# A change to a kernel

A Trainium2 kernel in raw Bass. Each change is traced through the code before it is run; then its result is given, and at the end why.

## The inputs

The reference program's inputs, by name, type and shape:

~~~text
x: float32 [8, 256, 32, 32]
L0_conv_ln_g: float32 [12, 256]
L0_conv_ln_b: float32 [12, 256]
L0_conv_proj_w: float32 [12, 256, 256]
L0_conv_proj_b: float32 [12, 256]
L0_conv_convf_w: float32 [12, 256, 256]
L0_conv_convf_b: float32 [12, 256]
L0_conv_convb_w: float32 [12, 256, 256]
L0_conv_convb_b: float32 [12, 256]
L0_conv_dbc_w: float32 [12, 64, 256]
L0_conv_dtp_w: float32 [12, 256, 32]
L0_conv_dtp_b: float32 [12, 256]
L0_conv_A_log: float32 [12, 256, 16]
L0_conv_D_param: float32 [12, 256]
~~~

## The kernel

This version passes the check below. Lines that stand in the diff are not repeated here, as marked.

~~~python
from contextlib import ExitStack
import concourse.bass as bass
from concourse import mybir
from concourse.alu_op_type import AluOpType as ALU
ACT = mybir.ActivationFunctionType
F32 = mybir.dt.float32
BF16 = mybir.dt.bfloat16
P = 128
HALF = 512
EPS = 1e-5
TABLES = "natural_log_exp_and_others"
def conv_seq_kernel(nc, x, ln_g, ln_b, proj_w, proj_b, convf_w, convf_b, convb_w, convb_b,
                    dbc_w, dtp_w, dtp_b, A_log, D_param, out):
    LAYERS, D = ln_g.shape
    NB, _, HH, WW = x.shape
    T = HH * WW
    DT = D // P
    NH = T // HALF
    RANK = dtp_w.shape[2]
    NS = A_log.shape[2]
    BC = 2 * NS
    DIRS = 2
    GROUPS = DIRS * NS
    TILES = GROUPS * DT
    FILLS = DT * NH
# ... lines 26 to 35 stand in the diff
    RAW_DMAS = 4 + 1 + 1 + N_VEC
    x_d = x.rearrange("b (c p) h w -> b p c (h w)", p=P)
    out_d = out.rearrange("b (c p) h w -> b p c (h w)", p=P)
    with ExitStack() as ctx:
        def sb(name, shape, dt=F32):
            return ctx.enter_context(nc.sbuf_tensor(name, shape, dt))
        def sem(name):
# ... lines 43 to 50 stand in the diff
        delta0 = sb("delta0", [P, DT, T])
        u0 = sb("u0", [P, DT, T])
        parts0 = sb("parts0", [P, T], BF16)
        delta1 = [sb(f"delta1_{s}", [P, DT, T]) for s in range(2)]
        u1 = [sb(f"u1_{s}", [P, DT, T]) for s in range(2)]
        parts1 = [sb(f"parts1_{s}", [P, T], BF16) for s in range(2)]
        a_step = [sb(f"a_step{s}", [P, DT, NS]) for s in range(2)]
        tmp = sb("tmp", [P, DT, T])
        xp = sb("xp", [P, DT, T])
        pre = sb("pre", [P, DT, T])
        xf = sb("xf", [P, DT, T])
        dbc = sb("dbc", [P, T])
        def delta_of(d, s):
            return delta1[s] if d else delta0
        def u_of(d, s):
            return u1[s] if d else u0
        def parts_of(d, s):
            return parts1[s] if d else parts0
        def xs_of(d, s):
            return w[s] if d else xf
        dA = [sb(f"dA{i}", [P, T]) for i in range(NDA)]
        ring = [sb(f"ring{i}", [P, T]) for i in range(NR)]
        c_sb = [sb(f"c{i}", [P, T]) for i in range(NC)]
        raw_w = sb("raw_w", [P, DT, D])
        raw_dbc = sb("raw_dbc", [P, D])
        raw_dtp = sb("raw_dtp", [P, DT, P])
        raw_vec = sb("raw_vec", [P, N_VEC, DT])
        raw_a = sb("raw_a", [P, DT, NS])
        wt = [sb(f"wt{i}", [P, DT, D]) for i in range(3)]
        wt_dbc = sb("wt_dbc", [P, 2 * DT, P])
        vec = sb("vec", [P, N_VEC, DT])
# ... lines 82 to 89 stand in the diff
        raw_loaded = sem("raw_loaded")
        square_loaded = sem("square_loaded")
        vec_copied = sem("vec_copied")
        turned = sem("turned")
        turned_out = sem("turned_out")
        bias_sum = sem("bias_sum")
        bias_ready = sem("bias_ready")
        a_exp = sem("a_exp")
        a_neg = sem("a_neg")
        scaled = sem("scaled")
        x_loaded = sem("x_loaded")
        stored = sem("stored")
        mean_ready = sem("mean_ready")
        centred = sem("centred")
        squared = sem("squared")
        var_ready = sem("var_ready")
        logvar = sem("logvar")
        rstd_ready = sem("rstd_ready")
        normed = sem("normed")
        proj_ready = sem("proj_ready")
        xp_ready = sem("xp_ready")
        conv_ready = sem("conv_ready")
        conv_out = sem("conv_out")
        abs_done = sem("abs_done")
        exp_done = sem("exp_done")
        ln_done = sem("ln_done")
        gate_log = sem("gate_log")
        gate_sig = sem("gate_sig")
        gate_ready = sem("gate_ready")
        xs_ready = sem("xs_ready")
        dbc_ready = sem("dbc_ready")
        dbc_out = sem("dbc_out")
        dtp_ready = sem("dtp_ready")
        dtp_out = sem("dtp_out")
        hi_ready = sem("hi_ready")
        rest_ready = sem("rest_ready")
        mid_ready = sem("mid_ready")
# ... lines 127 to 135 stand in the diff
        da_ready = sem("da_ready")
        v_ready = sem("v_ready")
        h_ready = sem("h_ready")
# ... lines 139 to 146 stand in the diff
        conv_chain = [1, 3]
        delta_chain = [2, 4]
        layers_steps = [(e, h) for h in range(NH) for e in range(DT)]
        def half(h):
            return slice(h * HALF, (h + 1) * HALF)
        def early(it, n):
            return isinstance(it, int) and it < n
        block = ctx.enter_context(nc.Block())
        def run_layers(weights, slots, prepare, begin, tail, load_raw, e, first=FIRST):
            def turn(it, s, more):
                slots(it, s, first, TILES, more > 0)
                if more:
                    slots(it + 1, 1 - s, 0, first, more > 1)
                else:
                    tail(it, s)
            load_raw(0)
            weights(0, 0)
            for k in range(TILES):
                prepare(k, 0, 0)
            begin()
            slots(0, 0, 0, first, True)
            with e.Fori(0, LAYERS - 1) as layer:
                load_raw(layer + 1)
                with e.Fori(0, NB // 2 - 1) as pair:
                    it = layer * NB + pair * 2
                    turn(it, 0, 2)
                    turn(it + 1, 1, 2)
                it = layer * NB + (NB - 2)
                turn(it, 0, 2)
                weights(layer + 1, it + 2)
                turn(it + 1, 1, 2)
            last = (LAYERS - 1) * NB
            with e.Fori(0, NB // 2 - 1) as pair:
                it = pair * 2 + last
                turn(it, 0, 2)
                turn(it + 1, 1, 2)
            turn(last + NB - 2, 0, 1)
            turn(last + NB - 1, 1, 0)
        def nothing(*_):
# ... lines 186 to 211 stand in the diff
            nc.gpsimd.memset(select[:], 0.0).then_inc(consts_clear, 1)
            nc.gpsimd.memset(raw_dtp[:], 0.0).then_inc(consts_ready, 1)
            nc.gpsimd.memset(mean_w[:], 1.0 / D).then_inc(consts_ready, 1)
            nc.gpsimd.memset(eps[:], EPS).then_inc(consts_ready, 1)
            pool.wait_ge(consts_clear, 2)
            nc.gpsimd.affine_select(out=ident[:], in_=ident[:], compare_op=ALU.not_equal, fill=1.0,
                                    base=0, pattern=[[-1, P]], channel_multiplier=1).then_inc(consts_ready, 1)
# ... lines 219 to 225 stand in the diff
            pool.sem_inc(p_ready, SEED)
# ... lines 227 to 233 stand in the diff
                for h in range(NH):
                    if k == 13 + 2 * h:
                        pool.wait_ge(rstd_ready, n * 2 + (h + 1))
                        pool.wait_ge(centred, n * 2 + (h + 1))
                        wh = w[s][:, :, half(h)]
                        nc.gpsimd.tensor_tensor(wh, wh, tmp[:, 0:1, half(h)].to_broadcast([P, DT, HALF]),
                                                ALU.mult).then_inc(normed, 1)
                if k == 24:
                    pool.wait_ge(gate_sig, n + 1)
                    if not early(n, 2):
                        pool.wait_ge(stored, (n - 1) * 16)
# ... lines 245 to 250 stand in the diff
                        nc.gpsimd.tensor_tensor(tmp[:, 0, :], dbc[:], ps[:], ALU.subtract).then_inc(rest_ready, 1)
                    if k == (43, 62)[d]:
                        pool.wait_ge(delta_ready, n * 2 + (d + 1))
                        if d == 0 and not early(n, 1):
# ... lines 255 to 269 stand in the diff
                    product(it, k, s)
                    if k == FIRST - 1 and not early(it, 1):
                        finish(it - 1, 1 - s)
                    if more:
                        prepare(k, it + 1, 1 - s)
            run_layers(nothing, slots, prepare, nothing, finish, nothing, pool)
        @block.scalar
        def _(act):
            nc.scalar.preload_act_table_set(TABLES)
            act.sem_inc(da_ready, SEED)
            act.wait_ge(consts_ready, 5)
            def load_square(j, one):
                wd = (proj_w, convf_w, convb_w)[j]
                act.dma_start(raw_w[:], wd[one].rearrange("o (c p) d -> p (o c) d", p=P)).then_inc(square_loaded, 16)
            def load_raw(layer):
                act.wait_ge(turned_out, layer * 4)
                act.wait_ge(vec_copied, layer)
                act.wait_ge(a_exp, layer)
                one = slice(layer, layer + 1) if isinstance(layer, int) else bass.ds(layer, 1)
                load_square(0, one)
                rows = dbc_w[one].rearrange("o e d -> (o e) d")
                for part in range(3):
                    act.dma_start(raw_dbc[BC * part:BC * (part + 1), :], rows[RANK:RANK + BC, :]).then_inc(raw_loaded, 16)
                act.dma_start(raw_dbc[3 * BC:3 * BC + RANK, :], rows[0:RANK, :]).then_inc(raw_loaded, 16)
                act.dma_start(raw_dtp[:, :, P - RANK:P],
                              dtp_w[one].rearrange("o (c p) r -> p (o c) r", p=P)).then_inc(raw_loaded, 16)
                act.dma_start(raw_a[:], A_log[one].rearrange("o (c p) n -> p (o c) n", p=P)).then_inc(raw_loaded, 16)
                for i, vd in enumerate((ln_g, ln_b, proj_b, convf_b, convb_b, dtp_b, D_param)):
                    act.dma_start(raw_vec[:, i, :], vd[one].rearrange("o (c p) -> p (o c)", p=P),
                                  allow_slow_non_contiguous=True).then_inc(raw_loaded, 16)
            def weights(layer, n):
                act.wait_ge(raw_loaded, (layer + 1) * (16 * RAW_DMAS))
                act.wait_ge(a_ready, n)
                nc.scalar.activation(a_cur[:], raw_a[:], ACT.Exp).then_inc(a_exp, 1)
                one = slice(layer, layer + 1) if isinstance(layer, int) else bass.ds(layer, 1)
                for j in range(4):
                    act.wait_ge(turned, layer * 4 + (j + 1))
# ... lines 307 to 313 stand in the diff
                d, n, c = k // (NS * DT), (k // DT) % NS, k % DT
                if k == 0:
                    act.wait_ge(a_ready, it + 1)
                if k % (TILES // 2) == 0:
                    act.wait_ge(delta_ready, it * 2 + (d + 1))
# ... lines 319 to 329 stand in the diff
                nc.scalar.activation(tmp[:], tmp[:], ACT.Exp, scale=-1.0).then_inc(exp_done, 1)
            def log1p(chain, n):
                act.wait_ge(exp_done, n * CHAINS + (chain + 1))
                nc.scalar.activation(tmp[:], tmp[:], ACT.Ln, bias=1.0).then_inc(ln_done, 1)
            def prepare(k, n, s):
                if k in (12, 14):
                    rstd(n, (k - 12) // 2)
                for h in range(NH):
                    if k == 10 + 2 * h:
                        act.wait_ge(centred, n * 2 + (h + 1))
                        act.wait_ge(delta_ready, n * 2)
                        nc.scalar.activation(pre[:, :, half(h)], w[s][:, :, half(h)], ACT.Square).then_inc(squared, 1)
# ... lines 342 to 348 stand in the diff
                    act.wait_ge(normed, n * 2 + 2)
                    abs_exp(0, n, xp)
                if k == 20:
                    log1p(0, n)
                if k == 23:
                    act.wait_ge(gate_log, n + 1)
                    nc.scalar.activation(tmp[:], tmp[:], ACT.Exp).then_inc(gate_sig, 1)
                for d in range(DIRS):
                    for i, (e, h) in enumerate(layers_steps):
                        if k == (20, 44)[d] + i:
                            act.wait_ge(conv_ready, n * (2 * FILLS) + (d * FILLS + i + 1))
                            if d == 0:
# ... lines 361 to 367 stand in the diff
                        if d == 0:
                            act.wait_ge(gate_ready, n + 1)
                        else:
                            act.wait_ge(delta_ready, n * 2 + 1)
                        abs_exp(conv_chain[d], n, pre)
                    if k == (27, 49)[d]:
                        log1p(conv_chain[d], n)
                    for h in range(NH):
# ... lines 376 to 392 stand in the diff
                            nc.scalar.copy(ps[rows, :], tmp[rows, 0, :]).then_inc(mid_ready, 1)
                    if k == (39, 59)[d]:
                        act.wait_ge(dtp_out, n * (2 * FILLS) + (d + 1) * FILLS)
                        act.wait_ge(parts_ready, n * 2 + (d + 1))
# ... lines 397 to 412 stand in the diff
            run_layers(weights, slots, prepare, nothing, nothing, load_raw, act, FIRST + AHEAD)
        @block.tensor
        def _(pe):
            pe.sem_inc(summed, SEED)
            pe.wait_ge(consts_ready, 5)
            def weights(layer, n):
                pe.wait_ge(raw_loaded, (layer + 1) * (16 * RAW_DMAS))
                pe.wait_ge(dtp_out, n * (2 * FILLS))
# ... lines 421 to 440 stand in the diff
                pe.wait_ge(bias_ready, layer + 1)
            def rep_b(it, g, s):
                d, n = g // NS, g % NS
                pe.wait_ge(parts_ready, it * 2 + (d + 1))
                pe.wait_ge(v_ready, tiles(it, DT * g))
                for h in range(NH):
# ... lines 447 to 462 stand in the diff
                if k == 0:
                    pe.wait_ge(gated, it)
                for h in range(NH):
# ... lines 466 to 522 stand in the diff
                run = run + 1 if (k in fills) == (k - 1 in fills) else 1
                if k in fills and run % 2 == 1:
                    now = min(now + 1, LAG_MOST)
                elif k > LAG0 and k not in fills and run % 2 == 0:
                    now = max(now - 1, LAG_LEAST if k < 57 else LAG0)
                if k >= 60:
                    now = LAG0
                lag.append(now)
            def add_due(it, k):
                for t in range(k - lag[k - 1], k - lag[k] + 1):
                    if t >= 0:
                        add_up(it, t)
                    elif not early(it, 1):
# ... lines 536 to 559 stand in the diff
            dve.sem_inc(h_ready, SEED)
# ... lines 561 to 573 stand in the diff
            def times_b(it, k, s):
                d, c = k // (NS * DT), k % DT
                if k % (TILES // 2) == 0:
                    dve.wait_ge(u_ready, it * 2 + (d + 1))
                dve.wait_ge(b_ready, it * GROUPS + (k // DT + 1))
                dve.wait_ge(summed, tiles(it, k + 1 - NR))
                nc.vector.tensor_tensor(ring[k % NR][:], u_of(d, s)[:, c, :], b_rep[:], ALU.mult).then_inc(v_ready, 1)
            def scan(it, k):
                d = k // (NS * DT)
                dve.wait_ge(v_ready, tiles(it, k + 1))
                dve.wait_ge(da_ready, tiles(it, k + 1))
                a, b = dA[k % NDA][:], ring[k % NR][:]
                if d:
                    a, b = a[:, ::-1], b[:, ::-1]
                nc.vector.tensor_tensor_scan(b, a, b, 0.0, ALU.mult, ALU.add).then_inc(h_ready, 1)
            def finish(it, s):
                dve.wait_ge(summed, tiles(it, TILES))
                nc.vector.tensor_tensor(z[s][:], y[:], z[s][:], ALU.mult).then_inc(gated, 1)
            def prepare(k, n, s):
                for h in range(NH):
                    if k == (8, 10)[h]:
                        dve.wait_ge(mean_ready, n * 2 + (h + 1))
# ... lines 596 to 602 stand in the diff
                    nc.vector.scalar_tensor_tensor(tmp[:], xp[:], 0.0, tmp[:], ALU.min,
                                                   ALU.subtract).then_inc(gate_log, 1)
                for d in range(DIRS):
# ... lines 606 to 612 stand in the diff
                        dve.wait_ge(ln_done, n * CHAINS + (delta_chain[d] + 1))
                        nc.vector.scalar_tensor_tensor(delta_of(d, s)[:], pre[:], 0.0, tmp[:], ALU.max,
                                                       ALU.add).then_inc(delta_ready, 1)
                for d in range(DIRS):
                    if k == (38, 58)[d]:
                        dve.wait_ge(mid_ready, n * 4 + (2 * d + 2))
                        ps, rows = parts_of(d, s), slice(2 * BC, 3 * BC)
                        nc.vector.tensor_tensor(ps[rows, :], tmp[rows, 0, :], ps[rows, :],
# ... lines 621 to 632 stand in the diff
                        times_b(it, g * DT + c, s)
                    for c in range(DT):
                        scan(it, g * DT + c)
                    if g == FINISH and not early(it, 1):
                        finish(it - 1, 1 - s)
                    if more:
                        for c in range(DT):
                            prepare(g * DT + c, it + 1, 1 - s)
            run_layers(weights, slots, prepare, nothing, finish, nothing, dve)
_INS = ['x'] + ['L0_conv_' + n for n in ('ln_g', 'ln_b', 'proj_w', 'proj_b', 'convf_w', 'convf_b', 'convb_w',
                                         'convb_b', 'dbc_w', 'dtp_w', 'dtp_b', 'A_log', 'D_param')]
_OUTS = [((8, 256, 32, 32), 'float32')]
def kernel(**inputs):
    import numpy as _np
    import concourse.bacc as _bacc
    from concourse import mybir as _mybir
    from concourse.bass_utils import run_bass_kernel_spmd as _run
    nc = _bacc.Bacc("TRN2", target_bir_lowering=False, num_devices=1)
    arrays, args = {}, []
    for name in _INS:
        a = _np.ascontiguousarray(inputs[name])
        arrays[f"in_{name}_dram"] = a
        args.append(nc.dram_tensor(f"in_{name}_dram", a.shape, _mybir.dt.from_np(a.dtype), kind="ExternalInput").ap())
    for i, (shape, dtype) in enumerate(_OUTS):
        dt = _mybir.dt.from_np(_np.dtype(dtype))
        args.append(nc.dram_tensor(f"out_{i}_dram", shape, dt, kind="ExternalOutput").ap())
    conv_seq_kernel(nc, *args)
    r = _run(nc, [arrays], core_ids=[0])
    got = tuple(r.results[0][f"out_{i}_dram"] for i in range(len(_OUTS)))
    return got[0]
~~~

## The check

Each version is built for the chip and then run in the instruction-level simulator with its race detector on. The run must end, and the outputs must be finite and agree with the reference within bounds. A version can fail by a data race, a semaphore race, a deadlock, NaN or inf, wrong values, a read of memory that it has not written, or a refusal by the build. The simulator fills memory that was never written with NaN and refuses most reads of bytes that still belong to an earlier tile. The race detector takes semaphore waits and drains, with what follows from them, as order. Queue order serves between TensorE's matmuls and transposes, except in the row-tile case below; on another engine it does not order a compute instruction's write after an earlier compute instruction's read, whatever the distance. It also counts as data races, when nothing orders them, two engines on one PSUM bank and 32-partition quadrant, reads included; two matmuls from different row tiles of one tiling mode into one bank and quadrant; and two Pool instructions in which different Q7 cores both read or both write the same 16 partitions, the cores being counted from each operand's start partition. A wait on an engine's compute instruction covers its earlier compute instructions. Most reads of SBUF or PSUM bytes last written under another tensor's name are refused, padding included.

## Change 1, to the kernel above

~~~diff
--- before.py
+++ after.py
@@ -26,10 +26,9 @@
     assert DT == 2 and NH == 2 and BC == 32 and RANK == 32 and NB % 2 == 0
     NDA, NR, NC = 2, 8, 4
     SEED = 8
-    LAG0, LAG_LEAST, LAG_MOST = 4, 3, 5
+    LAG0, LAG_LEAST, LAG_MOST = 5, 3, 5
     FIRST = 6
     FINISH = 2
-    C_LEAD = 3
     AHEAD = 2
     N_VEC = 7
     G_, B_, PB_, CFB_, CBB_, DTB_, DP_ = range(N_VEC)
@@ -43,8 +42,7 @@
             return ctx.enter_context(nc.semaphore(name))
         y = ctx.enter_context(nc.psum_tensor("y", [P, DT, T], F32))
         b_rep = ctx.enter_context(nc.psum_tensor("b_rep", [P, T], F32))
-        c_rep = ctx.enter_context(nc.psum_tensor("c_rep", [P, HALF], F32))
-        bank = ctx.enter_context(nc.psum_tensor("bank", [P, HALF], F32))
+        bank = [ctx.enter_context(nc.psum_tensor(f"bank{i}", [P, HALF], F32)) for i in range(2)]
         xin = sb("xin", [P, DT, T])
         w = [sb(f"w{s}", [P, DT, T]) for s in range(2)]
         z = [sb(f"z{s}", [P, DT, T]) for s in range(2)]
@@ -82,8 +80,10 @@
         pbias = sb("pbias", [P, DT])
         a_cur = sb("a_cur", [P, DT, NS])
         ident = sb("ident", [P, P])
+        diag_d = sb("diag_d", [P, DT, P])
         mean_w = sb("mean_w", [P, P])
-        select = sb("select", [P, BC, P], BF16)
+        select = sb("select", [P, NS, P], BF16)
+        c_rows = nc.dram_tensor("c_rows", (2, DIRS, NS, T), F32, kind="Internal").ap()
         eps = sb("eps", [P, 1])
         consts_clear = sem("consts_clear")
         consts_ready = sem("consts_ready")
@@ -127,9 +127,9 @@
         parts_ready = sem("parts_ready")
         delta_ready = sem("delta_ready")
         u_ready = sem("u_ready")
-        xsum_ready = sem("xsum_ready")
-        dxz_ready = sem("dxz_ready")
-        w_ready = sem("w_ready")
+        diag_ready = sem("diag_ready")
+        skip_summed = sem("skip_summed")
+        w_loaded = sem("w_loaded")
         a_ready = sem("a_ready")
         gated = sem("gated")
         out_ready = sem("out_ready")
@@ -139,8 +139,8 @@
         p_ready = sem("p_ready")
         summed = sem("summed")
         b_ready = sem("b_ready")
-        c_filled = sem("c_filled")
-        c_ready = sem("c_ready")
+        c_stored = sem("c_stored")
+        c_loaded = [sem(f"c_loaded{i}") for i in range(NC)]
         def tiles(it, k):
             return it * TILES + (SEED + k)
         CHAINS = 5
@@ -186,26 +186,42 @@
             pass
         @block.sync
         def _(sp):
-            def load(src, added, b):
-                sp.wait_ge(w_ready, added)
+            def load_c(it, g, s):
+                sp.wait_ge(p_ready, tiles(it, DT * (g + 1 - NC)))
+                sp.dma_start(c_sb[g % NC][:], c_rows[s, g // NS, g % NS:g % NS + 1, :].to_broadcast([P, T])
+                             ).then_inc(c_loaded[g % NC], 16)
+            def load_x(n, src, b):
+                sp.wait_ge(centred, n * 2)
                 sp.dma_start(xin[:], src[b]).then_inc(x_loaded, 16)
-            def store(finished, s, b):
-                sp.wait_ge(out_ready, finished)
+            def load_w(it, src, s, b):
+                sp.wait_ge(skip_summed, it * (DIRS * DT) + DIRS * DT)
+                sp.dma_start(w[s][:], src[b]).then_inc(w_loaded, 16)
+            def store(it, s, b):
+                sp.wait_ge(out_ready, it + 1)
                 sp.dma_start(out_d[b], z[s][:]).then_inc(stored, 16)
-            load(x_d, 0, 0)
-            load(x_d, 1, 1)
-            for it in range(NB - 2):
-                load(x_d, it + 2, it + 2)
-                store(it + 1, it % 2, it)
-            with sp.Fori(0, (LAYERS - 1)) as layer:
-                it0 = layer * NB + (NB - 2)
-                for k in range(NB):
-                    load(out_d, it0 + (k + 2), k)
-                    store(it0 + (k + 1), k % 2, (NB - 2 + k) % NB)
-            n = LAYERS * NB
-            for it in (n - 2, n - 1):
-                store(it + 1, it % 2, it % NB)
-            sp.wait_ge(stored, 16 * n)
+            def step(it, b, src, next_src, more=True):
+                s = b % 2
+                for g in range(GROUPS):
+                    if early(it, 1) and g % NS == 0:
+                        sp.wait_ge(c_stored, 16 * (g // NS + 1))
+                    load_c(it, g, s)
+                    if g == 3 and more:
+                        load_x(it + 1, next_src, (b + 1) % NB)
+                    if g == 7 and not early(it, 1):
+                        store(it - 1, 1 - s, (b - 1) % NB)
+                    if g == 24:
+                        load_w(it, src, s, b)
+            load_x(0, x_d, 0)
+            for b in range(NB):
+                step(b, b, x_d, x_d if b < NB - 1 else out_d)
+            with sp.Fori(1, LAYERS - 1) as layer:
+                for b in range(NB):
+                    step(layer * NB + b, b, out_d, out_d)
+            last = (LAYERS - 1) * NB
+            for b in range(NB):
+                step(last + b, b, out_d, out_d, b < NB - 1)
+            store(last + NB - 1, 1, NB - 1)
+            sp.wait_ge(stored, 16 * (last + NB))
         @block.gpsimd
         def _(pool):
             nc.gpsimd.memset(ident[:], 0.0).then_inc(consts_clear, 1)
@@ -219,7 +235,7 @@
             for part in range(3):
                 pool.wait_ge(consts_clear, 2 + part)
                 nc.gpsimd.affine_select(out=select[:], in_=select[:], compare_op=ALU.not_equal, fill=1.0,
-                                        base=-BC * part, pattern=[[-1, BC], [0, P]],
+                                        base=-BC * part, pattern=[[-1, NS], [0, P]],
                                         channel_multiplier=1).then_inc(consts_clear, 1)
             pool.wait_ge(consts_clear, 5)
             pool.sem_inc(consts_ready, 1)
@@ -227,7 +243,7 @@
             def product(it, k, s):
                 g = k // DT
                 pool.wait_ge(h_ready, tiles(it, k + 1))
-                pool.wait_ge(c_ready, it * (2 * GROUPS) + (2 * g + 2))
+                pool.wait_ge(c_loaded[g % NC], it * (16 * GROUPS // NC) + (16 * (g // NC) + 16))
                 nc.gpsimd.tensor_tensor(ring[k % NR][:], ring[k % NR][:], c_sb[g % NC][:],
                                         ALU.mult).then_inc(p_ready, 1)
             def prepare(k, n, s):
@@ -245,6 +261,8 @@
                     nc.gpsimd.tensor_tensor(z[s][:], xp[:], tmp[:], ALU.mult).then_inc(gate_ready, 1)
                 for d in range(DIRS):
                     ps = parts_of(d, s)
+                    if k == (45, 63)[d]:
+                        pool.wait_ge(c_stored, n * 32 + (16 * d + 16))
                     if k == (34, 55)[d]:
                         pool.wait_ge(hi_ready, n * 2 + (d + 1))
                         pool.wait_ge(xs_ready, n * 2 + (d + 1))
@@ -255,15 +273,9 @@
                             pool.wait_ge(v_ready, tiles(n - 1, TILES // 2))
                         nc.gpsimd.tensor_tensor(u_of(d, s)[:], delta_of(d, s)[:], xs_of(d, s)[:],
                                                 ALU.mult).then_inc(u_ready, 1)
-                if k == 52:
-                    pool.wait_ge(xs_ready, n * 2 + 2)
-                    nc.gpsimd.tensor_tensor(xf[:], xf[:], w[s][:], ALU.add).then_inc(xsum_ready, 1)
-                if k == 63:
-                    pool.wait_ge(dxz_ready, n * 2 + 2)
-                    pool.wait_ge(u_ready, n * 2 + 2)
-                    nc.gpsimd.tensor_tensor(w[s][:], xf[:], xin[:], ALU.add).then_inc(w_ready, 1)
             def finish(it, s):
                 pool.wait_ge(gated, it + 1)
+                pool.wait_ge(w_loaded, it * 16 + 16)
                 nc.gpsimd.tensor_tensor(z[s][:], z[s][:], w[s][:], ALU.add).then_inc(out_ready, 1)
             def slots(it, s, k0, k1, more):
                 for k in range(k0, k1):
@@ -307,7 +319,7 @@
                     if j < 2:
                         load_square(j + 1, one)
                     dst = wt[j][:].rearrange("p c d -> p (c d)") if j < 3 else wt_dbc[:].rearrange("p c d -> p (c d)")
-                    nc.scalar.copy(dst, bank[:]).then_inc(turned_out, 1)
+                    nc.scalar.copy(dst, bank[j % 2][:]).then_inc(turned_out, 1)
                 act.wait_ge(vec_copied, layer + 1)
                 act.wait_ge(bias_ready, layer + 1)
             def tile_exp(it, k, s):
@@ -319,11 +331,6 @@
                 act.wait_ge(h_ready, tiles(it, k + 1 - NDA))
                 nc.scalar.activation(dA[k % NDA][:], delta_of(d, s)[:, c, :], ACT.Exp,
                                      scale=a_step[s][:, c, n:n + 1]).then_inc(da_ready, 1)
-            def copy_c(it, k):
-                g, h = k // DT, k % DT
-                act.wait_ge(c_filled, it * (2 * GROUPS) + (2 * g + h + 1))
-                act.wait_ge(p_ready, tiles(it, DT * (g + 1 - NC)))
-                nc.scalar.copy(c_sb[g % NC][:, half(h)], c_rep[:]).then_inc(c_ready, 1)
             def abs_exp(chain, n, src):
                 nc.scalar.activation(tmp[:], src[:], ACT.Abs).then_inc(abs_done, 1)
                 act.wait_ge(abs_done, n * CHAINS + (chain + 1))
@@ -342,7 +349,7 @@
                 for i, (e, h) in enumerate(layers_steps):
                     if k == 15 + i:
                         act.wait_ge(proj_ready, n * FILLS + (i + 1))
-                        nc.scalar.activation(xp[:, e, half(h)], bank[:], ACT.Identity,
+                        nc.scalar.activation(xp[:, e, half(h)], bank[i % 2][:], ACT.Identity,
                                              bias=pbias[:, e:e + 1]).then_inc(xp_ready, 1)
                 if k == 19:
                     act.wait_ge(xp_ready, n * FILLS + FILLS)
@@ -361,7 +368,7 @@
                                 act.wait_ge(var_ready, n * 2 + 2)
                             else:
                                 act.wait_ge(delta_ready, n * 2 + 1)
-                            nc.scalar.activation(pre[:, e, half(h)], bank[:], ACT.Identity,
+                            nc.scalar.activation(pre[:, e, half(h)], bank[i % 2][:], ACT.Identity,
                                                  bias=vec[:, CFB_ + d, e:e + 1]).then_inc(conv_out, 1)
                     if k == (26, 48)[d]:
                         act.wait_ge(conv_out, n * (2 * FILLS) + (d + 1) * FILLS)
@@ -376,17 +383,21 @@
                         if k == (30, 52)[d] + h:
                             act.wait_ge(dbc_ready, n * 4 + (2 * d + h + 1))
                             act.wait_ge(parts_ready, n * 2 + d)
-                            nc.scalar.copy(dbc[:, half(h)], bank[:]).then_inc(dbc_out, 1)
+                            act.wait_ge(c_stored, n * 32 + 16 * d)
+                            nc.scalar.copy(dbc[:, half(h)], bank[h][:]).then_inc(dbc_out, 1)
                     for i, (e, h) in enumerate(layers_steps):
                         if k == (32, 54)[d] + i:
                             act.wait_ge(dtp_ready, n * (2 * FILLS) + (d * FILLS + i + 1))
                             act.wait_ge(xs_ready, n * 2 + (d + 1))
-                            nc.scalar.activation(pre[:, e, half(h)], bank[:], ACT.Identity,
+                            nc.scalar.activation(pre[:, e, half(h)], bank[i % 2][:], ACT.Identity,
                                                  bias=vec[:, DTB_, e:e + 1]).then_inc(dtp_out, 1)
                     ps = parts_of(d, s)
                     if k == (33, 54)[d]:
                         act.wait_ge(dbc_out, n * 4 + (2 * d + 2))
                         nc.scalar.copy(ps[:], dbc[:]).then_inc(hi_ready, 1)
+                        if not early(n, 1):
+                            act.wait_ge(p_ready, tiles(n - 1, 0))
+                        act.dma_start(c_rows[s, d], dbc[NS:2 * NS, :]).then_inc(c_stored, 16)
                     if k == (36, 57)[d]:
                         act.wait_ge(rest_ready, n * 2 + (d + 1))
                         for rows in (slice(BC, 2 * BC), slice(2 * BC, 3 * BC)):
@@ -397,16 +408,20 @@
                         abs_exp(delta_chain[d], n, pre)
                     if k == (40, 60)[d]:
                         log1p(delta_chain[d], n)
+                if k == 41:
+                    act.wait_ge(skip_summed, n * (DIRS * DT))
+                    for c in range(DT):
+                        nc.scalar.activation(diag_d[:, c, :], ident[:], ACT.Copy,
+                                             scale=vec[:, DP_, c:c + 1]).then_inc(diag_ready, 1)
             def rstd(n, h):
                 act.wait_ge(var_ready, n * 2 + (h + 1))
                 act.wait_ge(delta_ready, n * 2)
                 th = tmp[:, 0, half(h)]
-                nc.scalar.activation(th, bank[:], ACT.Ln, bias=eps[:, 0:1]).then_inc(logvar, 1)
+                nc.scalar.activation(th, bank[h][:], ACT.Ln, bias=eps[:, 0:1]).then_inc(logvar, 1)
                 act.wait_ge(logvar, n * 2 + (h + 1))
                 nc.scalar.activation(th, th, ACT.Exp, scale=-0.5).then_inc(rstd_ready, 1)
             def slots(it, s, k0, k1, more):
                 for k in range(k0, k1):
-                    copy_c(it, k)
                     tile_exp(it, k, s)
                     if more:
                         prepare(k - AHEAD, it + 1, 1 - s)
@@ -421,20 +436,20 @@
                 for j in range(4):
                     if j < 3:
                         pe.wait_ge(square_loaded, layer * 48 + (16 * j + 16))
-                    if j:
-                        pe.wait_ge(turned_out, layer * 4 + j)
+                    if j > 1:
+                        pe.wait_ge(turned_out, layer * 4 + (j - 1))
                     for q in range(4):
                         if j < 3:
                             src = raw_w[:, q % DT, (q // DT) * P:(q // DT + 1) * P]
                         else:
                             src = raw_dbc[:, q * P:(q + 1) * P] if q < DT else raw_dtp[:, q - DT, :]
-                        mm = pe.transpose(bank[:, q * P:(q + 1) * P], src, ident[:])
+                        mm = pe.transpose(bank[j % 2][:, q * P:(q + 1) * P], src, ident[:])
                     mm.then_inc(turned, 1)
                 pe.wait_ge(turned_out, layer * 4 + 4)
                 pe.wait_ge(vec_copied, layer + 1)
                 for e in range(DT):
                     for c in range(DT):
-                        mm = pe.matmul(bank[:, e:e + 1], wt[0][:, c, e * P:(e + 1) * P],
+                        mm = pe.matmul(bank[0][:, e:e + 1], wt[0][:, c, e * P:(e + 1) * P],
                                        vec[:, B_, c:c + 1], start=(c == 0), stop=(c == DT - 1))
                 mm.then_inc(bias_sum, 1)
                 pe.wait_ge(scaled, (layer + 1) * DT)
@@ -447,16 +462,6 @@
                     mm = pe.matmul(b_rep[:, half(h)], select[:, n, :], parts_of(d, s)[:, half(h)],
                                    start=True, stop=True)
                 mm.then_inc(b_ready, 1)
-            def rep_c(it, k, s):
-                g, h = k // DT, k % DT
-                d, n = g // NS, g % NS
-                pe.wait_ge(c_ready, it * (2 * GROUPS) + k)
-                if k == 0:
-                    pe.wait_ge(parts_ready, it * 2 + 1)
-                if k == TILES // 2:
-                    pe.wait_ge(parts_ready, it * 2 + 2)
-                pe.matmul(c_rep[:], select[:, NS + n, :], parts_of(d, s)[:, half(h)],
-                          start=True, stop=True).then_inc(c_filled, 1)
             def add_up(it, k):
                 c = k % DT
                 pe.wait_ge(p_ready, tiles(it, k + 1))
@@ -466,57 +471,60 @@
                     mm = pe.matmul(y[:, c, half(h)], ident[:], ring[k % NR][:, half(h)],
                                    start=(k < DT), stop=(k >= TILES - DT), skip_group_check=True)
                 mm.then_inc(summed, 1)
-            def over_channels(lhs, rhs, h):
+            def add_skip(it, s, d, c):
+                pe.wait_ge(diag_ready, it * DT + DT)
+                pe.wait_ge(xs_ready, it * 2 + (d + 1))
+                for h in range(NH):
+                    mm = pe.matmul(y[:, c, half(h)], diag_d[:, c, :], xs_of(d, s)[:, c, half(h)],
+                                   start=False, stop=False, skip_group_check=True)
+                mm.then_inc(skip_summed, 1)
+            def over_channels(dst, lhs, rhs, h):
                 for c in range(DT):
-                    mm = pe.matmul(bank[:], lhs(c), rhs[:, c, half(h)], start=(c == 0), stop=(c == DT - 1))
+                    mm = pe.matmul(dst[:], lhs(c), rhs[:, c, half(h)], start=(c == 0), stop=(c == DT - 1))
                 return mm
             def prepare(k, n, s):
                 for h in range(NH):
                     if k == (6, 9)[h]:
                         pe.wait_ge(x_loaded, (n + 1) * 16)
-                        if h == 0:
-                            pe.wait_ge(dtp_out, n * (2 * FILLS))
-                        else:
-                            pe.wait_ge(centred, n * 2 + 1)
-                        over_channels(lambda c: mean_w[:], xin, h).then_inc(mean_ready, 1)
+                        pe.wait_ge(dtp_out, n * (2 * FILLS))
+                        over_channels(bank[h], lambda c: mean_w[:], xin, h).then_inc(mean_ready, 1)
                     if k == (11, 13)[h]:
                         pe.wait_ge(squared, n * 2 + (h + 1))
-                        if h == 0:
-                            pe.wait_ge(centred, n * 2 + 2)
-                        else:
-                            pe.wait_ge(logvar, n * 2 + 1)
-                        over_channels(lambda c: mean_w[:], pre, h).then_inc(var_ready, 1)
+                        pe.wait_ge(centred, n * 2 + (h + 1))
+                        over_channels(bank[h], lambda c: mean_w[:], pre, h).then_inc(var_ready, 1)
                 for i, (e, h) in enumerate(layers_steps):
                     cols = slice(e * P, (e + 1) * P)
                     if k == 14 + i:
                         pe.wait_ge(normed, n * 2 + (h + 1))
-                        pe.wait_ge(xp_ready, n * FILLS + i)
-                        if i == 0:
-                            pe.wait_ge(logvar, n * 2 + 2)
-                        over_channels(lambda c: wt[0][:, c, cols], w[s], h).then_inc(proj_ready, 1)
+                        if i < 2:
+                            pe.wait_ge(logvar, n * 2 + (i + 1))
+                        else:
+                            pe.wait_ge(xp_ready, n * FILLS + (i - 1))
+                        over_channels(bank[i % 2], lambda c: wt[0][:, c, cols], w[s], h).then_inc(proj_ready, 1)
                     for d in range(DIRS):
                         if k == (19, 43)[d] + i:
-                            pe.wait_ge(conv_out, n * (2 * FILLS) + (d * FILLS + i))
-                            if i == 0 and d == 0:
-                                pe.wait_ge(xp_ready, (n + 1) * FILLS)
-                            if i == 0 and d == 1:
-                                pe.wait_ge(dtp_out, n * (2 * FILLS) + FILLS)
-                            over_channels(lambda c: wt[1 + d][:, c, cols], xp, h).then_inc(conv_ready, 1)
+                            if i < 2:
+                                if d == 0:
+                                    pe.wait_ge(xp_ready, n * FILLS + (i + 3))
+                                else:
+                                    pe.wait_ge(dtp_out, n * (2 * FILLS) + (i + 3))
+                            else:
+                                pe.wait_ge(xp_ready, n * FILLS + FILLS)
+                                pe.wait_ge(conv_out, n * (2 * FILLS) + (d * FILLS + i - 1))
+                            over_channels(bank[i % 2], lambda c: wt[1 + d][:, c, cols], xp, h).then_inc(conv_ready, 1)
                         if k == (31, 53)[d] + i:
-                            if i == 0:
-                                pe.wait_ge(dbc_out, n * 4 + (2 * d + 2))
-                            pe.wait_ge(dtp_out, n * (2 * FILLS) + (d * FILLS + i))
-                            pe.matmul(bank[:], wt_dbc[:, DT + e, :], dbc[:, half(h)],
+                            pe.wait_ge(dbc_out, n * 4 + (2 * d + 1 + (i if i < 2 else h)))
+                            if i >= 2:
+                                pe.wait_ge(dtp_out, n * (2 * FILLS) + (d * FILLS + i - 1))
+                            pe.matmul(bank[i % 2][:], wt_dbc[:, DT + e, :], dbc[:, half(h)],
                                       start=True, stop=True).then_inc(dtp_ready, 1)
                 for d in range(DIRS):
                     for h in range(NH):
                         if k == (29, 51)[d] + h:
                             pe.wait_ge(xs_ready, n * 2 + (d + 1))
-                            if h == 0:
-                                pe.wait_ge(conv_out, n * (2 * FILLS) + (d + 1) * FILLS)
-                            else:
-                                pe.wait_ge(dbc_out, n * 4 + (2 * d + 1))
-                            over_channels(lambda c: wt_dbc[:, c, :], xs_of(d, s), h).then_inc(dbc_ready, 1)
+                            pe.wait_ge(conv_out, n * (2 * FILLS) + (d * FILLS + 3 + h))
+                            over_channels(bank[h], lambda c: wt_dbc[:, c, :], xs_of(d, s), h).then_inc(dbc_ready, 1)
+            SKIPS = (24, 26, 37, 40)
             fills = {6, 9, 11, 13, *range(14, 18), *range(19, 23), *range(29, 35), *range(43, 47), *range(51, 57)}
             lag, now, run = [], LAG0, 0
             for k in range(TILES):
@@ -536,24 +544,21 @@
                         add_up(it - 1, t + TILES)
             def slots(it, s, k0, k1, more):
                 for k in range(k0, k1):
-                    if k == 0:
-                        rep_b(it, 0, s)
-                    if k % DT == 0 and k + DT < TILES:
-                        rep_b(it, k // DT + 1, s)
-                    if k + C_LEAD < TILES:
-                        rep_c(it, k + C_LEAD, s)
-                    elif more:
-                        rep_c(it + 1, k + C_LEAD - TILES, 1 - s)
+                    if k % DT == 0:
+                        if k + DT < TILES:
+                            rep_b(it, k // DT + 1, s)
+                        elif more:
+                            rep_b(it + 1, 0, 1 - s)
                     add_due(it, k)
+                    if k in SKIPS:
+                        i = SKIPS.index(k)
+                        add_skip(it, s, i // DT, i % DT)
                     if more:
                         prepare(k, it + 1, 1 - s)
             def tail(it, s):
                 for k in range(TILES - LAG0, TILES):
                     add_up(it, k)
-            def begin():
-                for k in range(C_LEAD):
-                    rep_c(0, k, 0)
-            run_layers(weights, slots, prepare, begin, tail, nothing, pe)
+            run_layers(weights, slots, prepare, lambda: rep_b(0, 0, 0), tail, nothing, pe)
         @block.vector
         def _(dve):
             dve.sem_inc(v_ready, SEED)
@@ -561,13 +566,13 @@
             def weights(layer, n):
                 dve.wait_ge(raw_loaded, (layer + 1) * (16 * RAW_DMAS))
                 dve.wait_ge(delta_ready, n * 2)
-                dve.wait_ge(dxz_ready, n * 2)
+                dve.wait_ge(diag_ready, n * DT)
                 nc.vector.tensor_copy(vec[:], raw_vec[:]).then_inc(vec_copied, 1)
                 dve.wait_ge(a_exp, layer + 1)
                 nc.vector.tensor_scalar(a_cur[:], a_cur[:], -1.0, None, ALU.mult).then_inc(a_neg, 1)
                 dve.wait_ge(bias_sum, layer + 1)
                 dve.wait_ge(vec_copied, layer + 1)
-                nc.vector.tensor_tensor(pbias[:], bank[:, 0:DT], vec[:, PB_, :], ALU.add).then_inc(bias_ready, 1)
+                nc.vector.tensor_tensor(pbias[:], bank[0][:, 0:DT], vec[:, PB_, :], ALU.add).then_inc(bias_ready, 1)
                 for c in range(DT):
                     nc.vector.tensor_scalar(wt[0][:, c, :], wt[0][:, c, :], vec[:, G_, c:c + 1], None,
                                             ALU.mult).then_inc(scaled, 1)
@@ -596,7 +601,7 @@
                         if not early(n, 2):
                             dve.wait_ge(out_ready, n - 1)
                         nc.vector.tensor_tensor(w[s][:, :, half(h)], xin[:, :, half(h)],
-                                                bank[:].unsqueeze(1).to_broadcast([P, DT, HALF]),
+                                                bank[h][:].unsqueeze(1).to_broadcast([P, DT, HALF]),
                                                 ALU.subtract).then_inc(centred, 1)
                 if k == 22:
                     dve.wait_ge(ln_done, n * CHAINS + 1)
@@ -606,7 +611,8 @@
                     if k == (28, 50)[d]:
                         dve.wait_ge(ln_done, n * CHAINS + (conv_chain[d] + 1))
                         dve.wait_ge(u_ready, n * 2 + d)
-                        dve.wait_ge(w_ready, n)
+                        if d == 0:
+                            dve.wait_ge(skip_summed, n * (DIRS * DT))
                         nc.vector.scalar_tensor_tensor(xs_of(d, s)[:], pre[:], 0.0, tmp[:], ALU.max,
                                                        ALU.add).then_inc(xs_ready, 1)
                     if k == (42, 61)[d]:
@@ -621,12 +627,6 @@
                                                 ALU.subtract).then_inc(parts_ready, 1)
                 if k == 56:
                     nc.vector.tensor_copy(a_step[s][:], a_cur[:]).then_inc(a_ready, 1)
-                if k == 57:
-                    dve.wait_ge(xsum_ready, n + 1)
-                    dve.wait_ge(gate_ready, n + 1)
-                    for c in range(DT):
-                        nc.vector.scalar_tensor_tensor(xf[:, c, :], xf[:, c, :], vec[:, DP_, c:c + 1],
-                                                       z[s][:, c, :], ALU.mult, ALU.mult).then_inc(dxz_ready, 1)
             def slots(it, s, k0, k1, more):
                 for g in range(k0 // DT, k1 // DT):
                     for c in range(DT):
~~~

### Trace

1. The diff, in order.
 - Constants: LAG0 4→5, C_LEAD dropped.
 - PSUM: c_rep and bank become bank[0], bank[1].
 - New SBUF diag_d; select shrinks to NS columns; new DRAM c_rows.
 - Semaphores: xsum/dxz/w_ready and c_filled/c_ready go; diag_ready, skip_summed, w_loaded, c_stored, c_loaded[4] come.
 - Sync: load_c, load_x, load_w, store, step.
 - Pool: product waits c_loaded; c_stored waits at 45 and 63; the xsum and w adds go; finish waits w_loaded.
 - ACT: copy_c goes, bank[i] reads, the c_rows store, diag_d at 41.
 - PE: rep_c goes, add_skip at SKIPS (24, 26, 37, 40), new bank waits, rep_b begin.
 - DVE: bank reads, xs wait on skip_summed, removal of slot 57.

2. PSUM space: y is 2·1024·4 = 8 KiB, 4 banks; b_rep 2; bank[0] and bank[1] one each. Total 8 of 8. SBUF: select loses 16·128·2 = 4096 bytes per partition and diag_d adds 1024, so use falls.

3. Does select still pick the B rows? The pattern `[[-1, NS], [0, P]]` with base -32·part fills 1 at partition 32·part + n, n = 0..15. B sits there in the hi, mid and low thirds. C occupies rows 16..31, and `dbc[NS:2 * NS, :]` is that block in fp32. Correct.

4. c_rows ordering. ACT waits `dbc_out` (both halves) before the DMA, so the source is written. Overwrite of slot s: `p_ready >= tiles(n - 1, 0)` means all products of n-2 are done, and each followed its c_loaded. For reads at it = 0, Sync waits c_stored 16 and 32. For it ≥ 1, load_c(it, 0) waits tiles(it, -6), product 57 of it-1, issued after Pool's wait at 45. Group 16 waits product 25 of it, after the wait at 63. dbc is rewritten only after `c_stored >= n*32 + 16d`. Closed.

5. c_sb slots: group g reuses slot g%4 after tiles(it, 2(g-3)), which is both products of group g-4. c_loaded[i] gains 8·16 = 128 per image and product waits it·128 + 16(g//4) + 16. One load per semaphore is in flight. The Trainium skill's DMA page asks for one semaphore per in-flight slot, which this has.

6. Could lag jump by two, now that LAG0 is 5 and LAG_LEAST 3? A jump would make add_due repeat a tile. By hand: 0..7 give 5; 8: 4; 9: 5; 24: 4; 26: 3; 29: 4; 31: 5; 36: 4; 38: 3; 43: 4; 45: 5; 48: 4; 50: 3; 51: 4; 53: 5; 57..63: 5. Every rise is by one, and lag[-1] = 5, so slot 0 starts at t = -5. Tail adds 59..63. No repeat.

7. y order: add_skip first comes at slot 24, after add_up(0) and add_up(1) at slots 5 and 6 started the four banks; it has `start=False`. It accumulates properly.

8. bank reuse, direction 0: conv i=0 waits xp_ready n·4+3, the third reader and last of bank[0]; i=1 waits n·4+4. Direction 1 waits dtp_out n·8+3 and n·8+4 the same way. The bias column in bank[0] is read by DVE before bias_ready, which PE waits. Closed.

9. xin and w: load_x(it+1) waits centred (it+1)·2, both subtractions of image it. load_w waits all four skips of image it before overwriting w[s]; Pool's u read at 62 happened in the image before, and its products are behind load_c(24)'s p_ready wait. Can load_w stall the c loads? PE reaches slot 40 with products up to about 37, while c up to group 24 (products up to 49) is already requested. That wait alone makes no cycle.

10. The DVE wait before xs. The lines are `if k == (28, 50)[d]:`, then `if d == 0:` and `dve.wait_ge(skip_summed, n * (DIRS * DT))`. prepare is called with n = it + 1 while image it runs. For n = 0 the threshold is 0. For n = 1, during image 0, it is 1·4 = 4. Which skips supply 4? add_skip increments once per call, at slots 24, 26, 37 and 40 of image 0: with `add_skip(it, s, i // DT, i % DT)` the first two serve d = 0 and the last two d = 1. So the wait demands the slot-37 and slot-40 skips, although xf is read only by those at 24 and 26.

11. Can PE reach slot 40 while DVE sits in prepare(28)? DVE's slots run, per g, times_b for both c, both scans, then prepare(2g) and prepare(2g+1). prepare(28) is inside g = 14, after times_b(0, 28) and times_b(0, 29). v_ready at that point is 8 + 30 = 38. PE in program order:
 - slot 24: add_skip(0, 0, 0, 0), skip_summed 1;
 - slot 26: add_skip(0, 0, 0, 1), skip_summed 2;
 - slot 28: rep_b(0, 15) waits v_ready tiles(0, 30) = 38, met;
 - slot 29: prepare(29, 1, 1) waits `xs_ready >= n * 2 + (d + 1)` = 3.
 xs_ready stands at 2 from image 0; its third increment is the instruction behind DVE's blocked wait.

12. Is there any other way out? Even past slot 29, slot 30's rep_b(0, 16) waits v_ready 8 + 32 = 40, and times_b(30), (31) belong to g = 15, after prepare(28). No other engine increments skip_summed, and nothing on DVE or PE can pass its own blocked wait. Image 0 runs with more true, in the first turn or earlier slots, so NB does not matter. The cycle is DVE(28, n=1) → PE slots 37 and 40 → PE slot 29 → DVE(28, n=1), on every schedule.

13. Remaining places. ACT's wait for skip_summed n·4 at prepare 41 lies at ACT slot 43, past PE slot 40, and would be reachable otherwise. diag_d is written before add_skip by the diag_ready n·2+2 wait. DVE's weights wait diag_ready n·DT before rewriting vec, covering the removed dxz_ready wait. No operand is seen that its engine cannot take: diag_d and xs are both fp32 in SBUF, and the DMAs touch only SBUF and DRAM.

14. Weighing: the accesses through image 0's early slots are ordered by printed waits, while the stall at DVE prepare(28) for image 1 is certain and comes before any image is finished. The forecast is a hang, with DVE waiting for skip_summed 4 at value 2 and PE waiting for xs_ready 3 at value 2.

Verdict before the run: it deadlocks (chance of passing: 3 in 100).

### Result

The version deadlocked.

~~~text
DeadlockException: Deadlock detected!
simulate(): machine quiescent with 7 timeline(s) still parked — deadlock:
  Core 0: DVE waits for PE, PE waits for DVE.
  The program has branches, so an instruction said to be still to come may never run.
  Core 0: DVE is stuck at I-13609 (TensorScalarPtr, kernel.py:616): skip_summed (Sem143) is 2 and must be >= 4. PE I-8997 (Matmult, kernel.py:478) adds 1 on each pass of its loop, and PE is stuck in that loop at I-9035; 31 more instructions would add to it.
  Core 0: PE is stuck at I-9035 (RegisterAlu, just before kernel.py:483): xs_ready (Sem131) is 2 and must be >= 3. DVE I-13609 (TensorScalarPtr, kernel.py:616) would add 1, but DVE is stuck at it; 13 more instructions would add to it.
  Core 0: PL is stuck at I-2572 (EventSemaphore, just before kernel.py:247): h_ready (Sem150) is 38 and must be >= 39. DVE I-13366 (TensorScalarPtr, kernel.py:593) adds 1 on each pass of its loop, and DVE is stuck in that loop at I-13609; 505 more instructions would add to it.
  Core 0: SP is stuck at I-97 (DMACopy, kernel.py:191): p_ready (Sem151) is 38 and must be >= 40. PL I-2426 (TensorTensor, kernel.py:247) adds 1 on each pass of its loop, and PL is stuck in that loop at I-2572; 505 more instructions would add to it.
  Core 0: ACT is stuck at I-5601 (Activation, kernel.py:332): h_ready (Sem150) is 38 and must be >= 39. DVE I-13366 (TensorScalarPtr, kernel.py:593) adds 1 on each pass of its loop, and DVE is stuck in that loop at I-13609; 505 more instructions would add to it.
~~~

## Trying a fix

Step 10, with step 11's cycle: DVE is held at skip_summed 2 of 4, PE at xs_ready 2 of 3. A repair must count only the slot-24 and slot-26 skips, which read xf: (n - 1) * 4 + 2. Moving skips earlier would disturb slots needlessly.

~~~diff
--- before.py
+++ after.py
@@ -612,6 +612,6 @@
                         dve.wait_ge(ln_done, n * CHAINS + (conv_chain[d] + 1))
                         dve.wait_ge(u_ready, n * 2 + d)
-                        if d == 0:
-                            dve.wait_ge(skip_summed, n * (DIRS * DT))
+                        if d == 0 and not early(n, 1):
+                            dve.wait_ge(skip_summed, (n - 1) * (DIRS * DT) + DT)
                         nc.vector.scalar_tensor_tensor(xs_of(d, s)[:], pre[:], 0.0, tmp[:], ALU.max,
                                                        ALU.add).then_inc(xs_ready, 1)
~~~

For n = 1 the wait is now 2, the value already reached, and those two skips cover every skip that reads xf. Image 0 needs no wait. ACT's full wait at prepare 41 stays, since diag_d serves all four skips, and PE slot 40 needs nothing behind it. Later layers, the DRAM reloads and the left-out lines have not yet been run, so a fault hidden there is the remaining risk. Chance of passing: 82 in 100.

The patched version passed the check.

The pass confirms that the count of two cures the deadlock and that later images and layers show no second fault in the check; the patched version was not run on a chip. Of image n - 1 the wait covers exactly the two skips that read `xf`, and the skips of earlier images in its count come before them in PE's queue, so it adds no order beyond need. Nothing of the change is given up. The try was wrong to say that the left-out lines had not yet been run: the lines that the listing leaves out stand in the diff, and some of them, such as two calls of `add_skip` and the first calls of `load_c`, ran before the stall.

## Why change 1 failed

The rule comes from the code: two engines stall for good when each waits for an increment queued behind the other's blocked wait. Before the change `dve.wait_ge(w_ready, n)` guarded the `xf` write; Pool raised that count in its prepare at 63, one image ahead, so it was met in time. The Trainium skill's hang page lists unsatisfiable semaphore waits as a cause of hangs, so a chip would hang too.

The trace in hindsight. The forecast was right. Steps 10 and 11 decided it, and step 14 gave the two counts that the message prints. The failing run settles the cycle only. The orderings closed in steps 4, 5, 8, 9 and 13 for later slots and images were first run in the patched version, whose pass reports no fault in them. Step 8 took the conv waits and the bias column, not every use of the banks.

To carry over. When a change adds a wait on a counter that several later slots raise, count which increments the protected buffer's readers really supply, and check that the producing engine reaches them before any wait of its own that only the guarded instruction, or one queued behind it, can satisfy.
